# A change to a kernel

A Trainium2 kernel in raw Bass. Each change is traced through the code before it is run; then its result is given, and at the end why.

## The inputs

From the reference program:

~~~python
kernel_name = 'mk_conv_seq_d1_conv_nchw512_026e51'
_drawn_inputs = setup_inputs
def setup_inputs(seed: int = 0):
    np.random.seed(seed)
    _w = jnp.asarray
    def _rec_inputs():
        import jax
        import jax.numpy as jnp
        _gk = jax.random.key(seed)
        x = -0.000125 + 0.9999 * jax.random.normal(jax.random.fold_in(_gk, 1), (16, 512, 64, 64), jnp.float32)
        return x
    x = _rec_inputs()
    def _L0_conv_setup():
        import jax, jax.numpy as jnp
        import numpy as np
        B, C, H, W = (16, 512, 64, 64)
        CQ = C // 8
        NEG_INF = -1e+30
        key = jax.random.key(seed)
        ks = jax.random.split(key, 8)
        x = jax.random.normal(ks[0], (B, C, H, W), dtype=jnp.float32)
        Wq = jax.random.normal(ks[1], (CQ, C), dtype=jnp.float32) * 0.02
        bq = jnp.zeros((CQ,), dtype=jnp.float32)
        Wk = jax.random.normal(ks[2], (CQ, C), dtype=jnp.float32) * 0.02
        bk = jnp.zeros((CQ,), dtype=jnp.float32)
        Wv = jax.random.normal(ks[3], (C, C), dtype=jnp.float32) * 0.02
        bv = jnp.zeros((C,), dtype=jnp.float32)
        gamma = jnp.array([0.5], dtype=jnp.float32)
        return {'x': x, 'Wq': Wq, 'bq': bq, 'Wk': Wk, 'bk': bk, 'Wv': Wv, 'bv': bv, 'gamma': gamma}
    _L0_conv_all = _L0_conv_setup()
    _L0_conv_in = {k: v for k, v in _L0_conv_all.items() if k in ('Wq', 'bq', 'Wk', 'bk', 'Wv', 'bv', 'gamma', )}
    del _L0_conv_all
    return {
        "x": x,
        "L0_conv_Wq": _L0_conv_in["Wq"],
        "L0_conv_bq": _L0_conv_in["bq"],
        "L0_conv_Wk": _L0_conv_in["Wk"],
        "L0_conv_bk": _L0_conv_in["bk"],
        "L0_conv_Wv": _L0_conv_in["Wv"],
        "L0_conv_bv": _L0_conv_in["bv"],
        "L0_conv_gamma": _L0_conv_in["gamma"],
    }
def setup_inputs(seed=0):
    import zlib
    import numpy as np
    out = dict(_drawn_inputs(seed))
    spreads = {'L0_conv_bq': (0.0, 0.461), 'L0_conv_bk': (0.0, 0.8), 'L0_conv_bv': (0.0, 0.1)}
    factors = {}
    for name, (base, spread) in spreads.items():
        noise = np.random.default_rng([zlib.crc32(name.encode()), seed]).standard_normal(out[name].shape)
        drawn = base * np.exp(spread * noise) if base else spread * noise
        out[name] = jnp.asarray(drawn.astype(out[name].dtype))
    for name, factor in factors.items():
        out[name] = (out[name] * factor).astype(out[name].dtype)
    return out
~~~

## The kernel

This version passes the check below. Parts that the changes do not touch are left out, as marked.

~~~python
from contextlib import ExitStack
import concourse.bass as bass
from concourse import mybir
ALU = mybir.AluOpType
ACT = mybir.ActivationFunctionType
F32 = mybir.dt.float32
F32R = mybir.dt.float32r
F16 = mybir.dt.float16
I32 = mybir.dt.int32
AX_X = mybir.AxisListType.X
RMAX = bass.bass_isa.ReduceOp.max
P = 128
NEG_INF = -1e30
P_SCALE = 2.0 ** 12
V_EXP = 14
MANT = 1 << 23
def criss_cross(nc, x, wqk_t, bqk, wv_t, wv, bv, gamma, out):
    B, C, H, W = x.shape
    CH = C // P
    CQ = wqk_t.shape[1] // 2
    HALF = H // 2
    PIX = H * W
    assert CQ == 64 and H == W == 64 and C == CH * P and bqk.shape[0] == P
    UNITS = 8
    ROWS = HALF // UNITS
    SPLITS = HALF // 2
    GROUPS = HALF // 4
    SET = 8
    SETS = HALF // SET
    APPLY = [("row", g) for g in range(SETS)] + [("col", g) for g in range(SETS)]
    TILES = SET * len(APPLY)
    COL_FROM = HALF
    QUARTER = H // 4
    EXP_AT = 5
    EARLY = 2
    ALL_SPLITS = 2 * SPLITS - EARLY // 2
    QK_SLOTS = 4
    RING = 7
    BEHIND_V = [("col", 0), ("x", 0), ("col", 1), ("x", 1), ("col", 2), ("col", 3), ("x", 2), ("col", 4), ("col", 5),
                ("x", 3), ("col", 6)] + [("col", n) for n in range(RING, HALF // 2)] + \
        [("x", 4), ("x", 5), ("x", 6)]
    STORES = [(0, 0), (1, 0), (1, 1), (1, 2), (1, 3), (0, 1), ("x", 7), (0, 2), (0, 3)] + \
        [(c, q) for c in (2, 3) for q in range(4)]
    POOL_QK = (0, 4, 8, 12)
    AHEAD = 3
    SETS_AT = (24, 28)
    TURN_LATE = 1
    EARLY_AMAX = 1
    STATS = 12
    AMAX_STEPS = UNITS + 5
    PITCH = HALF + 2
    v_dram = nc.dram_tensor("v_dram", (2, H, PITCH, 2 * C), F16, kind="Internal").ap()
    with ExitStack() as ctx:
        def sb(name, shape, dt):
            return ctx.enter_context(nc.sbuf_tensor(name, shape, dt))
        def sem(name):
            return ctx.enter_context(nc.semaphore(name))
        wv_hi = sb("wv_hi", [P, CH, C], F32R)
        wv_lo = sb("wv_lo", [P, CH, C], F32R)
        wqk_hi = sb("wqk_hi", [P, CH, P], F32R)
        wqk_lo = sb("wqk_lo", [P, CH, P], F32R)
        wqk_whole = sb("wqk_whole", [P, CH, P], F32)
        split_lo = sb("split_lo", [P, 2, 2, CH, P], F32R)
        pt = sb("pt", [P, 2, 2, SET, P], F16)
        ident = sb("ident", [P, P], F32)
        own = sb("own", [P, 64], F32)
# ... lines 67 to 76 left out
        l1_all = sb("l1_all", [P, 1], F32)
        amax_u = sb("amax_u", [P, UNITS], F32)
        amax_p = sb("amax_p", [P, 32], F32)
        amax_lanes = sb("amax_lanes", [32, P], F32)
        amax_top = sb("amax_top", [32, 1], F32)
        bound = sb("bound", [P, 1], F32)
        expo = sb("expo", [P, 1], I32)
        v_mul = sb("v_mul", [P, 1], F32)
        v_inv = sb("v_inv", [P, 1], F32)
        out_mul = sb("out_mul", [P, 1], F32)
# ... lines 87 to 90 left out
        mj_col = sb("mj_col", [P, HALF], F32)
        r_row = sb("r_row", [P, HALF], F32)
        def shared(*tensors):
            made = []
            for name, shape, dt in tensors[:-1]:
                with nc.sbuf_tensor(name, shape, dt) as t:
                    made.append(t)
            name, shape, dt = tensors[-1]
            return made + [sb(name, shape, dt)]
        pt_whole, split_hi = shared(("pt_whole", [P, 2, SET, 64], F32), ("split_hi", [P, 2, 2, CH, P], F32R))
        pt_first, queries, v_ring = shared(("pt_first", [P, 2, SET, 64], F32), ("queries", [CQ, PIX], F32),
                                           ("v_ring", [P, RING, 2, CH, 2 * P], F16))
        more_hi, s_row = shared(("more_hi", [P, 2, 2, CH, P], F32R), ("s_row", [P, HALF, 64], F32))
        more_lo, s_col = shared(("more_lo", [P, 2, 2, CH, P], F32R), ("s_col", [P, HALF, 64], F32))
        with nc.sbuf_tensor("before_weights", [P, CH * PIX - 2 * CH * C], F32), \
                nc.sbuf_tensor("wv_t_sb", [P, CH, C], F32) as wv_t_sb, \
                nc.sbuf_tensor("wv_sb", [P, CH, C], F32) as wv_sb:
            pass
        xs, v_rows, keys, q_cols = [None] * 2, [None] * 2, [None] * 2, [None] * 2
        for region in (1, 0):
            m = 1 - region
            with nc.sbuf_tensor(f"keys{m}", [CQ, PIX], F32) as keys[m], \
                    nc.sbuf_tensor(f"q_cols{m}", [CQ, HALF, P], F32) as q_cols[m]:
# ... lines 114 to 116 left out
        def v_tile(m, t):
            row = HALF * (t % 2) + t - t % 2
            return ap(v_rows[m][:, 0, row, :], [(2 * H * W, CH), (1, 2 * P)])
        ps = ctx.enter_context(nc.psum_tensor("ps", [P, 8, 512], F32))
        S_BANK, V_BANK, QK_BANK, PT_BANK = 0, 4, 6, 4
        V_BANKS, S_BANKS = 4, 4
        OUT_BANKS = (0, 1, 2, 3, 6, 7)
        OUTS = len(OUT_BANKS)
        w_loaded = sem("w_loaded")
        w_rest_loaded = sem("w_rest_loaded")
        w_split = sem("w_split")
        consts = sem("consts")
        ident_zero = sem("ident_zero")
        ident_made = sem("ident_made")
        own_step = sem("own_step")
# ... lines 132 to 134 left out
        hi_split = sem("hi_split")
        lo_split = sem("lo_split")
        lo_split_pool = sem("lo_split_pool")
        qk_mm = sem("qk_mm")
# ... lines 139 to 145 left out
        scale_step = sem("scale_step")
# ... lines 147 to 149 left out
        v_mm = sem("v_mm")
# ... lines 151 to 160 left out
        added = sem("added")
        def ap(base, dims):
            return bass.AP(base.tensor, base.offset, [base.ap[0], *[list(d) for d in dims]])
        def x_rows(m, r, n):
            return ap(xs[m][:, 0, r, :], [(HALF * W, 2 * CH), (1, n * W)])
        def x_tiles(m, j):
            return ap(xs[m][:, 0, 2 * j, :], [(W, 2), (HALF * W, 2 * CH), (1, W)])
        def rows_of(s):
            return s if s < SPLITS else s - SPLITS + EARLY // 2
        def split_for_v(t):
            return 0 if t < EARLY else SPLITS + (t - EARLY) // 2
        def slot(part, s):
            if s < SPLITS and s % QK_SLOTS >= 2:
                return {"hi": more_hi, "lo": more_lo}[part][:, s % 2]
            return {"hi": split_hi, "lo": split_lo}[part][:, rows_of(s) % 2]
        def by_row(split):
            return split.rearrange("p r c (a w) -> p r (c a) w", a=2)
        def unit_pixels(part, i):
            return part[:, ROWS * P * i:ROWS * P * (i + 1)]
        def by_parity(part, i):
            return unit_pixels(part, i).rearrange("p (r e j) -> p r e j", e=2, j=HALF)
        def col_keys(t, part):
            return ap(part[:, 2 * t:2 * t + 1], [(W, H), (1, 2)])
        def unit_pairs(t, b, m, i):
            chans = t[b].rearrange("(c p) h w -> p c h w", p=P)
            rows = [slice(a * HALF + ROWS * i, a * HALF + ROWS * (i + 1)) for a in range(2)]
            return [(chans[:, :, r, :].rearrange("p c h w -> p c (h w)"),
                     xs[m][:, :, r, :].rearrange("p c h w -> p c (h w)")) for r in rows]
        def over_line(stats):
            return stats[:].unsqueeze(2).to_broadcast([P, HALF, 64])
        def v_bank(t):
            return ps[:, V_BANK + t % V_BANKS, :].rearrange("p (c n) -> p c n", n=P)
        def pt_bank(g):
            return S_BANK + g if g < 2 else PT_BANK + g % 2
        def transposed(g, a, k):
            pairs = ps[64 * k:64 * k + 64, pt_bank(g), 64 * a:64 * a + 1]
            return ap(pairs, [(P, SET // 2), (1, HALF), (HALF, 2)] if g < SETS else [(P, SET // 2), (2, HALF), (1, 2)])
        def placed(g, part, a, k):
            pairs = pt[64 * a:64 * a + 64, g % 2, part].rearrange("p (i k) n -> p i k n", k=2)
            return pairs[:, :, k, 64 * a:64 * a + 64].rearrange("p i (j e) -> p i j e", e=2)
        def whole(g):
            return pt_first[:, g] if g < 2 else pt_whole[:, g % 2]
        def placed_whole(g, a, k):
            return whole(g)[64 * a:64 * a + 64].rearrange("p (i k) (j e) -> p i k j e", k=2, e=2)[:, :, k]
        def is_split(s):
            return s >= SPLITS or s % 2 == 0
        def by_pool(s):
            return is_split(s) and (s >= SPLITS or s in POOL_QK)
        def by_vector(s):
            return is_split(s) and not by_pool(s)
        DVE_SPLITS = sum(by_vector(s) for s in range(ALL_SPLITS))
        POOL_SPLITS = sum(by_pool(s) for s in range(ALL_SPLITS))
        HI_SPLITS = DVE_SPLITS + POOL_SPLITS
        def wait_hi_split(eng, b, s):
            eng.wait_ge(hi_split, b * HI_SPLITS + sum(is_split(r) for r in range(s + 1)))
        def wait_lo_split(eng, b, s):
            if by_pool(s):
                n = sum(by_pool(r) for r in range(s + 1))
                eng.wait_ge(lo_split_pool, b * POOL_SPLITS + n)
            else:
                n = sum(by_vector(r) for r in range(s + 1))
                eng.wait_ge(lo_split, b * DVE_SPLITS + n)
        def split_low(eng, b, m, s):
            wait_hi_split(eng, b, s)
            if s < SPLITS:
                eng.wait_ge(x_loaded[s // 2], b * 32 + 32)
            slot_free(eng, b, s)
            eng.tensor_tensor(by_row(slot("lo", s)), x_tiles(m, rows_of(s)), by_row(slot("hi", s)).bitcast(F32),
                              ALU.subtract).then_inc(lo_split_pool if by_pool(s) else lo_split, 1)
        def slot_free(eng, b, s):
            if s < QK_SLOTS:
                return
            j = rows_of(s)
            if s == QK_SLOTS:
                eng.wait_ge(v_mm, b * HALF + EARLY)
            elif s < SPLITS:
                eng.wait_ge(qk_mm, b * SPLITS + s - QK_SLOTS + 1)
            elif j <= 2:
                eng.wait_ge(qk_mm, b * SPLITS + SPLITS - QK_SLOTS + j % 2 + 1)
            else:
                eng.wait_ge(v_mm, b * HALF + 2 * j - 2)
        block = ctx.enter_context(nc.Block())
        @block.sync
        def _(sp):
            def load(b, m, i):
                for src, dst in unit_pairs(x, b, m, i):
                    sp.dma_start(dst, src).then_inc(x_loaded[i], 16)
            sp.dma_start(wqk_whole[:], wqk_t.rearrange("(c p) n -> p c n", p=P)).then_inc(w_loaded, 16)
            sp.dma_start(bqk_sb[:], bqk).then_inc(w_loaded, 16)
            sp.dma_start(wv_t_sb[:], wv_t.rearrange("(c p) n -> p c n", p=P)).then_inc(w_loaded, 16)
            load(0, 0, 0)
            sp.dma_start(gamma_sb[:], gamma).then_inc(w_rest_loaded, 16)
            sp.dma_start(bv_sb[:], bv).then_inc(w_rest_loaded, 16)
            sp.dma_start(wv_sb[:], wv.rearrange("(c p) n -> p c n", p=P)).then_inc(w_rest_loaded, 16)
            for i in range(1, UNITS):
                load(0, 0, i)
            def column_tiles(b, n):
                if n >= RING:
                    sp.wait_ge(out_mm, b * TILES + COL_FROM + 2 * (n - RING) + 2)
                sp.dma_start(v_ring[:, n % RING].rearrange("p t c s -> p (t c s)"),
                             v_dram[:, :, 2 * n:2 * n + 2, :].rearrange("a h t c -> (a h) (t c)")
                             ).then_inc(col_loaded[n % RING], 16)
            def next_unit(b, m, i):
                sp.wait_ge(out_mm, b * TILES + ROWS * (i + 1))
                load(b + 1, 1 - m, i)
            def store(b, m, c, q):
                rows = slice(QUARTER * q, QUARTER * (q + 1))
                chans = out[b].rearrange("(c p) h w -> c p h w", p=P)
                sp.dma_start(chans[c, :, rows, :].rearrange("p h w -> p (h w)"),
                             xs[m][:, c, rows, :].rearrange("p h w -> p (h w)")).then_inc(stored[c][q], 16)
            def image(b, m, following):
                for t in range(HALF):
                    sp.wait_ge(v_hi, b * HALF + t + 1)
                    sp.wait_ge(v_lo, b * HALF + t + 1)
                    for a in range(2):
                        for side in range(2):
                            first = 64 * a + side
                            sp.dma_start(v_dram[side, 2 * t + a, 0:HALF, :].rearrange("w (c s) -> w c s", c=CH),
                                         v_tile(m, t)[first:first + W - side:2]).then_inc(v_stored, 16)
                sp.wait_ge(v_stored, b * (HALF * 64) + HALF * 64)
                sp.wait_ge(pt_lo, b * len(APPLY) + 2)
                for what, n in BEHIND_V:
                    if what == "col":
                        column_tiles(b, n)
                    elif following:
                        next_unit(b, m, n)
                sp.wait_ge(added, b * TILES + TILES)
                for what, n in STORES:
                    if what == "x" and following:
                        next_unit(b, m, n)
                    elif what != "x":
                        store(b, m, what, n)
            if B > 2:
                with sp.Fori(0, B - 2, 2) as b:
                    for m in range(2):
                        image(b + m, m, True)
            image(B - 2, 0, True)
            image(B - 1, 1, False)
            for q in range(4):
                sp.wait_ge(stored[0][q], 16 * B + 16)
            for c in range(1, CH):
                sp.wait_ge(stored[c][0], 64 * B + 16)
        @block.tensor
        def _(pe):
            pe.wait_ge(w_split, 4)
            pe.wait_ge(consts, 4)
            pe.wait_ge(ident_made, 1)
            def products(dst, chunks):
                for c, (lh, ll, rh, rl) in enumerate(chunks):
                    pe.matmul(dst, lh, rh, start=(c == 0), stop=False)
                    pe.matmul(dst, lh, rl, start=False, stop=False)
                    last = pe.matmul(dst, ll, rh, start=False, stop=(c == CH - 1))
                return last
            def split_ready(b, s):
                wait_hi_split(pe, b, s)
                wait_lo_split(pe, b, s)
            def v_tiles(b, start, end):
                for t in range(start, end):
                    hi, lo = (slot(part, split_for_v(t))[:, t % 2] for part in ("hi", "lo"))
                    if t % 2 == 0:
                        split_ready(b, split_for_v(t))
                    if t >= V_BANKS:
                        pe.wait_ge(v_lo, b * HALF + t - V_BANKS + 1)
                    elif t >= V_BANKS - 2:
                        pe.wait_ge(q_made, b * UNITS + UNITS - (V_BANKS - 1 - t))
                        pe.wait_ge(k_made, b * UNITS + UNITS - (V_BANKS - 1 - t))
                    last = products(ps[:, V_BANK + t % V_BANKS, :],
                                    [(hi[:, c], lo[:, c], wv_hi[:, c], wv_lo[:, c]) for c in range(CH)])
                    last.then_inc(v_mm, 1)
            def image(b, m):
                for s in range(SPLITS):
# ... lines 332 to 339 left out
                    else:
                        pe.wait_ge(x_loaded[s // 2], b * 32 + 32)
                        for c in range(CH):
                            chunk = ap(xs[m][:, c, 2 * s, :], [(W, 2), (HALF * W, 2), (1, W)])
                            last = pe.matmul(dst, wqk_whole[:, c], chunk, start=(c == 0), stop=(c == CH - 1))
                    last.then_inc(qk_mm, 1)
                    if s == 0:
                        v_tiles(b, 0, EARLY)
                for n in range(2 * GROUPS):
                    if n < GROUPS:
                        pe.wait_ge(q_made, b * UNITS + n + 1)
# ... lines 351 to 353 left out
                    if n >= S_BANKS:
                        pe.wait_ge(s_out, b * 2 * GROUPS + n - S_BANKS + 1)
                    for k in range(4):
                        t = 4 * (n % GROUPS) + k
# ... lines 358 to 364 left out
                def transposes(g):
                    kind, n = APPLY[g]
                    src = s_row if kind == "row" else s_col
                    if g in (2, 3):
                        pe.wait_ge(v_lo, b * HALF + HALF - V_BANKS + g % 2 + 1)
                    for k in range(SET // 2):
                        t = SET * n + 2 * k
                        last = pe.transpose(ps[:, pt_bank(g), P * k:P * k + P],
                                            src[:, t:t + 2, :].rearrange("p k u -> p (k u)"), ident[:])
                    last.then_inc(pt_mm, 1)
                v_tiles(b, EARLY, SETS_AT[0])
                pe.wait_ge(probs, b * 2 + 1)
                transposes(0)
                v_tiles(b, *SETS_AT)
# ... lines 379 to 418 left out
        def _(act):
            act.wait_ge(w_loaded, 16 * 3)
            act.activation(wqk_hi[:], wqk_whole[:], ACT.Copy).then_inc(w_split, 1)
            act.activation(wv_hi[:], wv_t_sb[:], ACT.Copy).then_inc(w_split, 1)
            def split(b, m, s):
                if s < SPLITS and s % 2 == 0:
                    act.wait_ge(x_loaded[s // 2], b * 32 + 32)
                slot_free(act, b, s)
                act.activation(by_row(slot("hi", s)), x_tiles(m, rows_of(s)), ACT.Copy).then_inc(hi_split, 1)
            def image(b, m):
                for s in range(AHEAD):
                    if is_split(s):
                        split(b, m, s)
                for i in range(UNITS):
                    for s in (2 * i + AHEAD, 2 * i + AHEAD + 1):
                        if s < SPLITS + 2 and is_split(s):
                            split(b, m, s)
                    act.wait_ge(qk_mm, b * SPLITS + 2 * i + 2)
                    act.activation(by_parity(queries, i),
                                   ap(ps[0:CQ, QK_BANK + i % 2, 0:1], [(W, 2 * ROWS), (1, 2), (2, HALF)]),
                                   ACT.Identity, bias=bqk_sb[0:CQ, :]).then_inc(q_made, 1)
                for n in range(2 * GROUPS):
                    act.wait_ge(s_mm, b * 2 * GROUPS + n + 1)
                    dst = s_row if n < GROUPS else s_col
                    half_step, step = (64, 1) if n < GROUPS else (1, 2)
                    for a in range(2):
                        src = ap(ps[64 * a:64 * a + 64, S_BANK + n % S_BANKS, half_step * a:half_step * a + 1],
                                 [(P, 4), (step, 64)])
                        t = 4 * (n % GROUPS)
                        last = act.activation(dst[64 * a:64 * a + 64, t:t + 4, :], src, ACT.Copy)
                    last.then_inc(s_out, 1)
                def probabilities_out(g):
                    act.wait_ge(pt_mm, b * len(APPLY) + g + 1)
                    if g >= 2:
                        act.wait_ge(out_mm, b * TILES + SET * (g - 1))
                        act.wait_ge(pt_lo, b * len(APPLY) + g - 1)
                    for semaphore, dst in ((pt_hi, lambda a, k: placed(g, 0, a, k)),
                                           (pt_out, lambda a, k: placed_whole(g, a, k))):
                        for k in range(2):
                            for a in range(2):
                                last = act.activation(dst(a, k), transposed(g, a, k), ACT.Copy)
                        last.then_inc(semaphore, 1)
                act.wait_ge(scale_step, b * 4 + 3)
                for c in (2, 3):
                    act.wait_ge(stored[c][0], b * 64 + 16)
                for j in range(SPLITS):
                    for t in (2 * j, 2 * j + 1):
                        act.wait_ge(v_mm, b * HALF + t + 1)
                        act.activation(v_tile(m, t)[:, :, 0:P], v_bank(t), ACT.Copy,
                                       scale=v_mul[:, 0:1]).then_inc(v_hi, 1)
                    if 1 <= j < SPLITS - 2:
                        split(b, m, split_for_v(2 * j + 4))
                    if 2 * j in SETS_AT:
                        probabilities_out(SETS_AT.index(2 * j))
                    if j % 2 == 1:
                        wait_lo_split(act, b, split_for_v(2 * j))
                        for c in range(CH):
                            place = ap(xs[m][:, c, ROWS * (j // 2), :], [(HALF * W, 2), (1, ROWS * W)])
                            last = act.activation(place, place, ACT.Identity, bias=gbv[:, c:c + 1])
                        last.then_inc(biased, 1)
                    if j in (EXP_AT, EXP_AT + 1):
                        n = j - EXP_AT
                        act.wait_ge(shifted, b * 2 + n + 1)
                        s = (s_row, s_col)[n]
                        act.activation(s[:], s[:], ACT.Exp).then_inc(exped, 1)
                for g in range(2, len(APPLY)):
                    probabilities_out(g)
                act.wait_ge(pt_lo, b * len(APPLY) + len(APPLY))
# ... lines 487 to 490 left out
        def _(dve):
            dve.memset(pt[:], 0.0).then_inc(consts, 1)
            dve.memset(amax_p[:], 0.0).then_inc(consts, 1)
            dve.memset(neg_inf[:], NEG_INF).then_inc(consts, 1)
            dve.wait_ge(w_loaded, 16 * 3)
            dve.wait_ge(w_split, 2)
            dve.tensor_tensor(wqk_lo[:], wqk_whole[:], wqk_hi[:].bitcast(F32), ALU.subtract).then_inc(w_split, 1)
            dve.tensor_tensor(wv_lo[:], wv_t_sb[:], wv_hi[:].bitcast(F32), ALU.subtract).then_inc(w_split, 1)
            dve.wait_ge(w_rest_loaded, 16 * 3)
            dve.tensor_reduce(l1[:], wv_sb[:], AX_X, ALU.add, apply_absolute_value=True).then_inc(l1_step, 1)
            dve.wait_ge(l1_step, 1)
            dve.tensor_reduce(l1p[:], l1[:], AX_X, ALU.max).then_inc(l1_step, 1)
            dve.tensor_scalar(gbv[:], bv_sb[:], gamma_sb[:, 0:1], None, ALU.mult).then_inc(consts, 1)
            dve.tensor_scalar(gsc[:], gamma_sb[:], 1.0 / P_SCALE, None, ALU.mult).then_inc(l1_step, 1)
            dve.wait_ge(l1_step, 4)
            dve.wait_ge(own_step, 4)
            dve.wait_ge(consts, 4)
            def swap(dst, src):
                for q, r in ((0, 0), (1, 2), (2, 1), (3, 3)):
                    last = dve.transpose(dst[32 * r:32 * r + 32, :], src[32 * q:32 * q + 32, :])
                return last
            def image(b, m):
                def split_next(s):
                    if s < SPLITS and by_vector(s):
                        split_low(dve, b, m, s)
                def step(n):
                    dve.wait_ge(stat, b * STATS + n)
                def amax_of_unit(i):
                    dve.wait_ge(x_loaded[i], b * 32 + 32)
                    dve.tensor_reduce(amax_u[:, i:i + 1], x_rows(m, ROWS * i, ROWS), mybir.AxisListType.XY, ALU.max,
                                      apply_absolute_value=True).then_inc(amax_step, 1)
# ... lines 522 to 544 left out
                dve.tensor_scalar(mj_row[0:32, :], amax_top[:].to_broadcast([32, 32]), 1.0, None,
                                  ALU.mult).then_inc(amax_step, 1)
                dve.wait_ge(amax_step, b * AMAX_STEPS + UNITS + 4)
                for q in range(4):
                    last = dve.transpose(mj_col[32 * q:32 * q + 32, :], mj_row[0:32, :])
                last.then_inc(amax_step, 1)
                dve.wait_ge(amax_step, b * AMAX_STEPS + UNITS + 5)
                dve.tensor_scalar(bound[:], mj_col[:, 0:1], l1_all[:, 0:1], 2.0 ** -90, ALU.mult,
                                  ALU.max).then_inc(scale_step, 1)
                dve.wait_ge(scale_step, b * 4 + 1)
                dve.tensor_scalar(expo[:], bound[:].bitcast(I32), 0x7F800000, None,
                                  ALU.bitwise_and).then_inc(scale_step, 1)
                dve.wait_ge(scale_step, b * 4 + 2)
                dve.tensor_scalar(v_inv[:].bitcast(I32), expo[:], float(-V_EXP * MANT), None, ALU.add)
                dve.tensor_scalar(v_mul[:].bitcast(I32), expo[:], -1.0, float((254 + V_EXP) * MANT), ALU.mult,
                                  ALU.add).then_inc(scale_step, 1)
                dve.wait_ge(scale_step, b * 4 + 3)
                dve.tensor_scalar(out_mul[:], v_inv[:], gsc[:, 0:1], None, ALU.mult).then_inc(scale_step, 1)
                for j in range(SPLITS):
                    for t in (2 * j, 2 * j + 1):
                        if t == 0:
                            dve.wait_ge(s_out, b * 2 * GROUPS + 2 * GROUPS)
                        dve.wait_ge(v_hi, b * HALF + t + 1)
                        dve.scalar_tensor_tensor(out=v_tile(m, t)[:, :, P:2 * P], in0=v_bank(t),
                                                 scalar=v_mul[:, 0:1], in1=v_tile(m, t)[:, :, 0:P], op0=ALU.mult,
                                                 op1=ALU.subtract).then_inc(v_lo, 1)
                    if j == 0:
                        dve.tensor_reduce(m_row[:], s_row[:], AX_X, ALU.max).then_inc(stat, 1)
                    if j == 1:
                        dve.copy_predicated(s_col[:], ap(own[:], [(0, HALF), (1, 64)]).bitcast(I32),
# ... lines 575 to 588 left out
                    if j == EXP_AT + 2:
# ... lines 590 to 600 left out
                        step(11)
                        swap(mj_col, mj_row).then_inc(stat, 1)
                        step(12)
                    if j in (EXP_AT + 3, EXP_AT + 4):
                        s, r = ((s_row, mj_row), (s_col, mj_col))[j - EXP_AT - 3]
                        dve.tensor_tensor(s[:], s[:], over_line(r), ALU.mult).then_inc(probs, 1)
                dve.wait_ge(biased, b * UNITS + UNITS)
                dve.wait_ge(scale_step, b * 4 + 4)
                for t in range(HALF):
                    dve.wait_ge(out_mm, b * TILES + t + 1)
                    place = x_rows(m, t, 1)
                    sums = ps[:, OUT_BANKS[t % OUTS], :].rearrange("p (c n) -> p c n", n=W)
                    dve.scalar_tensor_tensor(out=place, in0=sums, scalar=out_mul[:, 0:1], in1=place,
                                             op0=ALU.mult, op1=ALU.add).then_inc(added, 1)
                dve.wait_ge(added, b * TILES + COL_FROM)
                for t in range(0, HALF, 2):
# ... lines 617 to 626 left out
        def _(pool):
# ... lines 628 to 645 left out
            def wait(semaphore, value, n):
                pool.wait_ge(semaphore, value)
                pool.tensor_tensor(tick[:, n:n + 1], zero[:], zero[:], ALU.add)
            def image(b, m):
                def turn_q(i):
                    pool.wait_ge(q_made, b * UNITS + i + 1)
                    if i == 0:
                        pool.wait_ge(stored[1][0], b * 64 + 16)
                    for a in range(2):
                        src = ap(queries[:, ROWS * P * i + W * a:ROWS * P * i + W * a + 1],
                                 [(P, ROWS), (HALF, 2), (1, HALF)])
                        dst = ap(q_cols[m][:, 0, HALF * a + ROWS * i:HALF * a + ROWS * i + 1],
                                 [(1, ROWS), (64, 2), (P, HALF)])
                        last = pool.tensor_tensor(dst, src, ap(zero[0:CQ], [(0, ROWS), (0, 2), (0, HALF)]), ALU.add)
                    last.then_inc(q_turned, 1)
                def split_next(s):
                    if by_pool(s) and s < SPLITS + 2:
                        split_low(pool, b, m, s)
                for s in range(AHEAD):
                    split_next(s)
                for i in range(UNITS):
                    split_next(2 * i + AHEAD)
                    split_next(2 * i + AHEAD + 1)
                    if i >= TURN_LATE:
                        turn_q(i - TURN_LATE)
                for i in range(UNITS - TURN_LATE, UNITS):
                    turn_q(i)
                for s in range(SPLITS + 2, ALL_SPLITS):
                    split_low(pool, b, m, s)
                for g in range(len(APPLY)):
                    if g == 0:
                        pool.wait_ge(lo_split_pool, (b + 1) * POOL_SPLITS)
                    pool.wait_ge(pt_hi, b * len(APPLY) + g + 1)
                    pool.wait_ge(pt_out, b * len(APPLY) + g + 1)
                    for a in range(2):
                        half = slice(64 * a, 64 * a + 64)
                        high, low = (pt[half, g % 2, part, :, half] for part in range(2))
                        last = pool.tensor_tensor(low, whole(g)[half], high, ALU.subtract)
                    last.then_inc(pt_lo, 1)
# ... lines 685 to 687 left out
_OUT = ((16, 512, 64, 64), "float32")
def kernel(x, L0_conv_Wq, L0_conv_bq, L0_conv_Wk, L0_conv_bk, L0_conv_Wv, L0_conv_bv, L0_conv_gamma):
# ... lines 690 to 704 left out
    args = [nc.dram_tensor(name, a.shape, mybir.dt.from_np(a.dtype), kind="ExternalInput").ap()
            for name, a in arrays.items()]
    shape, dtype = _OUT
    args.append(nc.dram_tensor("out_dram", shape, mybir.dt.from_np(np.dtype(dtype)), kind="ExternalOutput").ap())
# ... lines 709 to 711 left out
~~~

## The check

Each version is built for the chip and then run in the instruction-level simulator with its race detector on. The run must end, and the outputs must be finite and agree with the reference within bounds. A version can fail by a data race, a semaphore race, a deadlock, NaN or inf, wrong values, a read of memory that it has not written, or a refusal by the build. The simulator fills memory that was never written with NaN and refuses most reads of bytes that still belong to an earlier tile. The race detector takes semaphore waits and drains, with what follows from them, as order. Queue order serves between TensorE's matmuls and transposes, except in the row-tile case below; on another engine it does not order a compute instruction's write after an earlier compute instruction's read, whatever the distance. It also counts as data races, when nothing orders them, two engines on one PSUM bank and 32-partition quadrant, reads included; two matmuls from different row tiles of one tiling mode into one bank and quadrant; and two Pool instructions in which different Q7 cores both read or both write the same 16 partitions, the cores being counted from each operand's start partition. A wait on an engine's compute instruction covers its earlier compute instructions. Most reads of SBUF or PSUM bytes last written under another tensor's name are refused, padding included.

## Change 1, to the kernel above

~~~diff
--- before.py
+++ after.py
@@ -32,8 +32,8 @@
     COL_FROM = HALF
     QUARTER = H // 4
     EXP_AT = 5
-    EARLY = 2
-    ALL_SPLITS = 2 * SPLITS - EARLY // 2
+    ALL_SPLITS = 2 * SPLITS
+    TOP = 14
     QK_SLOTS = 4
     RING = 7
     BEHIND_V = [("col", 0), ("x", 0), ("col", 1), ("x", 1), ("col", 2), ("col", 3), ("x", 2), ("col", 4), ("col", 5),
@@ -45,7 +45,9 @@
     AHEAD = 3
     SETS_AT = (24, 28)
     TURN_LATE = 1
-    EARLY_AMAX = 1
+    EARLY_AMAX = 5
+    SPLITS_AT = GROUPS + 4
+    SCALE_STEPS = 9
     STATS = 12
     AMAX_STEPS = UNITS + 5
     PITCH = HALF + 2
@@ -55,12 +57,11 @@
             return ctx.enter_context(nc.sbuf_tensor(name, shape, dt))
         def sem(name):
             return ctx.enter_context(nc.semaphore(name))
-        wv_hi = sb("wv_hi", [P, CH, C], F32R)
-        wv_lo = sb("wv_lo", [P, CH, C], F32R)
+        wv_hi = sb("wv_hi", [P, CH, C], F16)
+        wv_lo = sb("wv_lo", [P, CH, C], F16)
         wqk_hi = sb("wqk_hi", [P, CH, P], F32R)
         wqk_lo = sb("wqk_lo", [P, CH, P], F32R)
         wqk_whole = sb("wqk_whole", [P, CH, P], F32)
-        split_lo = sb("split_lo", [P, 2, 2, CH, P], F32R)
         pt = sb("pt", [P, 2, 2, SET, P], F16)
         ident = sb("ident", [P, P], F32)
         own = sb("own", [P, 64], F32)
@@ -80,6 +81,11 @@
         amax_lanes = sb("amax_lanes", [32, P], F32)
         amax_top = sb("amax_top", [32, 1], F32)
         bound = sb("bound", [P, 1], F32)
+        x_top, x_expo = sb("x_top", [P, 1], F32), sb("x_expo", [P, 1], I32)
+        x_mul, x_inv = sb("x_mul", [P, 1], F32), sb("x_inv", [P, 1], F32)
+        w_top, w_expo = sb("w_top", [P, 1], F32), sb("w_expo", [P, 1], I32)
+        w_mul, w_inv = sb("w_mul", [P, 1], F32), sb("w_inv", [P, 1], F32)
+        v_raw = sb("v_raw", [P, 1], F32)
         expo = sb("expo", [P, 1], I32)
         v_mul = sb("v_mul", [P, 1], F32)
         v_inv = sb("v_inv", [P, 1], F32)
@@ -97,7 +103,9 @@
                     made.append(t)
             name, shape, dt = tensors[-1]
             return made + [sb(name, shape, dt)]
-        pt_whole, split_hi = shared(("pt_whole", [P, 2, SET, 64], F32), ("split_hi", [P, 2, 2, CH, P], F32R))
+        half_lo, split_lo = shared(("half_lo", [P, 2, 2, CH, P], F16), ("split_lo", [P, 2, 2, CH, P], F32R))
+        pt_whole, half_hi, split_hi = shared(("pt_whole", [P, 2, SET, 64], F32), ("half_hi", [P, 2, 2, CH, P], F16),
+                                             ("split_hi", [P, 2, 2, CH, P], F32R))
         pt_first, queries, v_ring = shared(("pt_first", [P, 2, SET, 64], F32), ("queries", [CQ, PIX], F32),
                                            ("v_ring", [P, RING, 2, CH, 2 * P], F16))
         more_hi, s_row = shared(("more_hi", [P, 2, 2, CH, P], F32R), ("s_row", [P, HALF, 64], F32))
@@ -125,6 +133,8 @@
         w_loaded = sem("w_loaded")
         w_rest_loaded = sem("w_rest_loaded")
         w_split = sem("w_split")
+        wv_step = sem("wv_step")
+        x_scaled = sem("x_scaled")
         consts = sem("consts")
         ident_zero = sem("ident_zero")
         ident_made = sem("ident_made")
@@ -166,15 +176,19 @@
         def x_tiles(m, j):
             return ap(xs[m][:, 0, 2 * j, :], [(W, 2), (HALF * W, 2 * CH), (1, W)])
         def rows_of(s):
-            return s if s < SPLITS else s - SPLITS + EARLY // 2
+            return s % SPLITS
         def split_for_v(t):
-            return 0 if t < EARLY else SPLITS + (t - EARLY) // 2
+            return SPLITS + t // 2
         def slot(part, s):
             if s < SPLITS and s % QK_SLOTS >= 2:
                 return {"hi": more_hi, "lo": more_lo}[part][:, s % 2]
-            return {"hi": split_hi, "lo": split_lo}[part][:, rows_of(s) % 2]
+            if s >= SPLITS:
+                return {"hi": half_hi, "lo": half_lo}[part][:, s % 2]
+            return {"hi": split_hi, "lo": split_lo}[part][:, s % 2]
         def by_row(split):
             return split.rearrange("p r c (a w) -> p r (c a) w", a=2)
+        def by_line(half):
+            return half.rearrange("p c (a w) -> p (c a) w", a=2)
         def unit_pixels(part, i):
             return part[:, ROWS * P * i:ROWS * P * (i + 1)]
         def by_parity(part, i):
@@ -205,7 +219,7 @@
         def is_split(s):
             return s >= SPLITS or s % 2 == 0
         def by_pool(s):
-            return is_split(s) and (s >= SPLITS or s in POOL_QK)
+            return is_split(s) and (s > SPLITS or s in POOL_QK)
         def by_vector(s):
             return is_split(s) and not by_pool(s)
         DVE_SPLITS = sum(by_vector(s) for s in range(ALL_SPLITS))
@@ -225,18 +239,23 @@
             if s < SPLITS:
                 eng.wait_ge(x_loaded[s // 2], b * 32 + 32)
             slot_free(eng, b, s)
-            eng.tensor_tensor(by_row(slot("lo", s)), x_tiles(m, rows_of(s)), by_row(slot("hi", s)).bitcast(F32),
-                              ALU.subtract).then_inc(lo_split_pool if by_pool(s) else lo_split, 1)
+            if s < SPLITS:
+                done = eng.tensor_tensor(by_row(slot("lo", s)), x_tiles(m, s), by_row(slot("hi", s)).bitcast(F32),
+                                         ALU.subtract)
+            else:
+                for r in range(2):
+                    done = eng.scalar_tensor_tensor(out=by_line(slot("lo", s)[:, r]), in0=x_rows(m, 2 * rows_of(s) + r, 1),
+                                                    scalar=x_mul[:, 0:1], in1=by_line(slot("hi", s)[:, r]),
+                                                    op0=ALU.mult, op1=ALU.subtract)
+            done.then_inc(lo_split_pool if by_pool(s) else lo_split, 1)
         def slot_free(eng, b, s):
             if s < QK_SLOTS:
                 return
             j = rows_of(s)
-            if s == QK_SLOTS:
-                eng.wait_ge(v_mm, b * HALF + EARLY)
-            elif s < SPLITS:
+            if s < SPLITS:
                 eng.wait_ge(qk_mm, b * SPLITS + s - QK_SLOTS + 1)
-            elif j <= 2:
-                eng.wait_ge(qk_mm, b * SPLITS + SPLITS - QK_SLOTS + j % 2 + 1)
+            elif j < 2:
+                eng.wait_ge(qk_mm, b * SPLITS + SPLITS - QK_SLOTS + 1)
             else:
                 eng.wait_ge(v_mm, b * HALF + 2 * j - 2)
         block = ctx.enter_context(nc.Block())
@@ -302,7 +321,7 @@
                 sp.wait_ge(stored[c][0], 64 * B + 16)
         @block.tensor
         def _(pe):
-            pe.wait_ge(w_split, 4)
+            pe.wait_ge(w_split, 2)
             pe.wait_ge(consts, 4)
             pe.wait_ge(ident_made, 1)
             def products(dst, chunks):
@@ -343,8 +362,6 @@
                             chunk = ap(xs[m][:, c, 2 * s, :], [(W, 2), (HALF * W, 2), (1, W)])
                             last = pe.matmul(dst, wqk_whole[:, c], chunk, start=(c == 0), stop=(c == CH - 1))
                     last.then_inc(qk_mm, 1)
-                    if s == 0:
-                        v_tiles(b, 0, EARLY)
                 for n in range(2 * GROUPS):
                     if n < GROUPS:
                         pe.wait_ge(q_made, b * UNITS + n + 1)
@@ -372,7 +389,8 @@
                         last = pe.transpose(ps[:, pt_bank(g), P * k:P * k + P],
                                             src[:, t:t + 2, :].rearrange("p k u -> p (k u)"), ident[:])
                     last.then_inc(pt_mm, 1)
-                v_tiles(b, EARLY, SETS_AT[0])
+                pe.wait_ge(wv_step, 5)
+                v_tiles(b, 0, SETS_AT[0])
                 pe.wait_ge(probs, b * 2 + 1)
                 transposes(0)
                 v_tiles(b, *SETS_AT)
@@ -419,25 +437,32 @@
         def _(act):
             act.wait_ge(w_loaded, 16 * 3)
             act.activation(wqk_hi[:], wqk_whole[:], ACT.Copy).then_inc(w_split, 1)
-            act.activation(wv_hi[:], wv_t_sb[:], ACT.Copy).then_inc(w_split, 1)
             def split(b, m, s):
                 if s < SPLITS and s % 2 == 0:
                     act.wait_ge(x_loaded[s // 2], b * 32 + 32)
                 slot_free(act, b, s)
-                act.activation(by_row(slot("hi", s)), x_tiles(m, rows_of(s)), ACT.Copy).then_inc(hi_split, 1)
+                if s < SPLITS:
+                    act.activation(by_row(slot("hi", s)), x_tiles(m, s), ACT.Copy).then_inc(hi_split, 1)
+                else:
+                    act.activation(by_row(slot("hi", s)), x_tiles(m, rows_of(s)), ACT.Copy,
+                                   scale=x_mul[:, 0:1]).then_inc(hi_split, 1)
             def image(b, m):
                 for s in range(AHEAD):
                     if is_split(s):
                         split(b, m, s)
                 for i in range(UNITS):
                     for s in (2 * i + AHEAD, 2 * i + AHEAD + 1):
-                        if s < SPLITS + 2 and is_split(s):
+                        if s < SPLITS and is_split(s):
                             split(b, m, s)
                     act.wait_ge(qk_mm, b * SPLITS + 2 * i + 2)
                     act.activation(by_parity(queries, i),
                                    ap(ps[0:CQ, QK_BANK + i % 2, 0:1], [(W, 2 * ROWS), (1, 2), (2, HALF)]),
                                    ACT.Identity, bias=bqk_sb[0:CQ, :]).then_inc(q_made, 1)
                 for n in range(2 * GROUPS):
+                    if n == SPLITS_AT:
+                        act.wait_ge(x_scaled, b + 1)
+                        for s in (SPLITS, SPLITS + 1):
+                            split(b, m, s)
                     act.wait_ge(s_mm, b * 2 * GROUPS + n + 1)
                     dst = s_row if n < GROUPS else s_col
                     half_step, step = (64, 1) if n < GROUPS else (1, 2)
@@ -458,7 +483,7 @@
                             for a in range(2):
                                 last = act.activation(dst(a, k), transposed(g, a, k), ACT.Copy)
                         last.then_inc(semaphore, 1)
-                act.wait_ge(scale_step, b * 4 + 3)
+                act.wait_ge(scale_step, b * SCALE_STEPS + 8)
                 for c in (2, 3):
                     act.wait_ge(stored[c][0], b * 64 + 16)
                 for j in range(SPLITS):
@@ -466,7 +491,7 @@
                         act.wait_ge(v_mm, b * HALF + t + 1)
                         act.activation(v_tile(m, t)[:, :, 0:P], v_bank(t), ACT.Copy,
                                        scale=v_mul[:, 0:1]).then_inc(v_hi, 1)
-                    if 1 <= j < SPLITS - 2:
+                    if j < SPLITS - 2:
                         split(b, m, split_for_v(2 * j + 4))
                     if 2 * j in SETS_AT:
                         probabilities_out(SETS_AT.index(2 * j))
@@ -493,9 +518,8 @@
             dve.memset(amax_p[:], 0.0).then_inc(consts, 1)
             dve.memset(neg_inf[:], NEG_INF).then_inc(consts, 1)
             dve.wait_ge(w_loaded, 16 * 3)
-            dve.wait_ge(w_split, 2)
+            dve.wait_ge(w_split, 1)
             dve.tensor_tensor(wqk_lo[:], wqk_whole[:], wqk_hi[:].bitcast(F32), ALU.subtract).then_inc(w_split, 1)
-            dve.tensor_tensor(wv_lo[:], wv_t_sb[:], wv_hi[:].bitcast(F32), ALU.subtract).then_inc(w_split, 1)
             dve.wait_ge(w_rest_loaded, 16 * 3)
             dve.tensor_reduce(l1[:], wv_sb[:], AX_X, ALU.add, apply_absolute_value=True).then_inc(l1_step, 1)
             dve.wait_ge(l1_step, 1)
@@ -503,6 +527,18 @@
             dve.tensor_scalar(gbv[:], bv_sb[:], gamma_sb[:, 0:1], None, ALU.mult).then_inc(consts, 1)
             dve.tensor_scalar(gsc[:], gamma_sb[:], 1.0 / P_SCALE, None, ALU.mult).then_inc(l1_step, 1)
             dve.wait_ge(l1_step, 4)
+            dve.tensor_scalar(w_top[:], l1_all[:], 2.0 ** -90, None, ALU.max).then_inc(wv_step, 1)
+            dve.wait_ge(wv_step, 1)
+            dve.tensor_scalar(w_expo[:], w_top[:].bitcast(I32), 0x7F800000, None, ALU.bitwise_and).then_inc(wv_step, 1)
+            dve.wait_ge(wv_step, 2)
+            dve.tensor_scalar(w_inv[:].bitcast(I32), w_expo[:], float(-TOP * MANT), None, ALU.add)
+            dve.tensor_scalar(w_mul[:].bitcast(I32), w_expo[:], -1.0, float((254 + TOP) * MANT), ALU.mult,
+                              ALU.add).then_inc(wv_step, 1)
+            dve.wait_ge(wv_step, 3)
+            dve.tensor_scalar(wv_hi[:], wv_t_sb[:], w_mul[:, 0:1], None, ALU.mult).then_inc(wv_step, 1)
+            dve.wait_ge(wv_step, 4)
+            dve.scalar_tensor_tensor(out=wv_lo[:], in0=wv_t_sb[:], scalar=w_mul[:, 0:1], in1=wv_hi[:], op0=ALU.mult,
+                                     op1=ALU.subtract).then_inc(wv_step, 1)
             dve.wait_ge(own_step, 4)
             dve.wait_ge(consts, 4)
             def swap(dst, src):
@@ -549,16 +585,27 @@
                     last = dve.transpose(mj_col[32 * q:32 * q + 32, :], mj_row[0:32, :])
                 last.then_inc(amax_step, 1)
                 dve.wait_ge(amax_step, b * AMAX_STEPS + UNITS + 5)
+                dve.tensor_scalar(x_top[:], mj_col[:, 0:1], 2.0 ** -90, None, ALU.max).then_inc(scale_step, 1)
                 dve.tensor_scalar(bound[:], mj_col[:, 0:1], l1_all[:, 0:1], 2.0 ** -90, ALU.mult,
                                   ALU.max).then_inc(scale_step, 1)
-                dve.wait_ge(scale_step, b * 4 + 1)
+                dve.wait_ge(scale_step, b * SCALE_STEPS + 2)
+                dve.tensor_scalar(x_expo[:], x_top[:].bitcast(I32), 0x7F800000, None,
+                                  ALU.bitwise_and).then_inc(scale_step, 1)
                 dve.tensor_scalar(expo[:], bound[:].bitcast(I32), 0x7F800000, None,
                                   ALU.bitwise_and).then_inc(scale_step, 1)
-                dve.wait_ge(scale_step, b * 4 + 2)
-                dve.tensor_scalar(v_inv[:].bitcast(I32), expo[:], float(-V_EXP * MANT), None, ALU.add)
-                dve.tensor_scalar(v_mul[:].bitcast(I32), expo[:], -1.0, float((254 + V_EXP) * MANT), ALU.mult,
+                dve.wait_ge(scale_step, b * SCALE_STEPS + 4)
+                dve.tensor_scalar(x_mul[:].bitcast(I32), x_expo[:], -1.0, float((254 + TOP) * MANT), ALU.mult,
+                                  ALU.add).then_inc(x_scaled, 1)
+                split_low(dve, b, m, SPLITS)
+                dve.tensor_scalar(x_inv[:].bitcast(I32), x_expo[:], float(-TOP * MANT), None,
                                   ALU.add).then_inc(scale_step, 1)
-                dve.wait_ge(scale_step, b * 4 + 3)
+                dve.tensor_scalar(v_inv[:].bitcast(I32), expo[:], float(-V_EXP * MANT), None,
+                                  ALU.add).then_inc(scale_step, 1)
+                dve.tensor_scalar(v_raw[:].bitcast(I32), expo[:], -1.0, float((254 + V_EXP) * MANT), ALU.mult,
+                                  ALU.add).then_inc(scale_step, 1)
+                dve.wait_ge(scale_step, b * SCALE_STEPS + 7)
+                dve.tensor_scalar(v_mul[:], v_raw[:], x_inv[:, 0:1], w_inv[:, 0:1], ALU.mult,
+                                  ALU.mult).then_inc(scale_step, 1)
                 dve.tensor_scalar(out_mul[:], v_inv[:], gsc[:, 0:1], None, ALU.mult).then_inc(scale_step, 1)
                 for j in range(SPLITS):
                     for t in (2 * j, 2 * j + 1):
@@ -605,7 +652,7 @@
                         s, r = ((s_row, mj_row), (s_col, mj_col))[j - EXP_AT - 3]
                         dve.tensor_tensor(s[:], s[:], over_line(r), ALU.mult).then_inc(probs, 1)
                 dve.wait_ge(biased, b * UNITS + UNITS)
-                dve.wait_ge(scale_step, b * 4 + 4)
+                dve.wait_ge(scale_step, b * SCALE_STEPS + 9)
                 for t in range(HALF):
                     dve.wait_ge(out_mm, b * TILES + t + 1)
                     place = x_rows(m, t, 1)
@@ -659,7 +706,7 @@
                         last = pool.tensor_tensor(dst, src, ap(zero[0:CQ], [(0, ROWS), (0, 2), (0, HALF)]), ALU.add)
                     last.then_inc(q_turned, 1)
                 def split_next(s):
-                    if by_pool(s) and s < SPLITS + 2:
+                    if by_pool(s) and s < SPLITS:
                         split_low(pool, b, m, s)
                 for s in range(AHEAD):
                     split_next(s)
@@ -670,7 +717,7 @@
                         turn_q(i - TURN_LATE)
                 for i in range(UNITS - TURN_LATE, UNITS):
                     turn_q(i)
-                for s in range(SPLITS + 2, ALL_SPLITS):
+                for s in range(SPLITS + 1, ALL_SPLITS):
                     split_low(pool, b, m, s)
                 for g in range(len(APPLY)):
                     if g == 0:
~~~

### Trace

1. Hunks in order.
   - Constants: `EARLY` goes, `ALL_SPLITS = 2 * SPLITS` = 32, `TOP = 14`, `EARLY_AMAX` 1→5, `SPLITS_AT` = 12, `SCALE_STEPS` = 9.
   - Buffers: `wv_hi`/`wv_lo` become F16. `half_lo` shares with `split_lo`; `half_hi` shares with `pt_whole` and `split_hi`. Nine [P,1] scalars are new.
   - Semaphores: `wv_step` and `x_scaled`.
   - Helpers: `rows_of`, `split_for_v`, `slot`, `by_line`, `by_pool`, `split_low`, `slot_free`.
   - PE: waits `w_split` 2 and `wv_step` 5; V tiles 0 and 1 move behind the scores.
   - ACT: splits 16 and 17 at n = 12, scaled by `x_mul`; `scale_step` waits renumbered.
   - DVE: scaled weight split, new scale chain, `split_low` for 16.
   - Pool: splits 17..31.

2. Space. `wv_hi` and `wv_lo` were 4·512·4 = 8 KiB each and are now 4 KiB each. The halves live inside shared places and the scalars are tiny, so the total shrinks.

3. Weight chain. `w_split` gets ACT 1 and DVE 2; DVE waits 1, PE waits 2. `wv_step` gets `w_top` 1, `w_expo` 2, `w_mul` 3, `wv_hi` 4, `wv_lo` 5. Each reader waits for its producer: 1, 2, 3, 4, and PE 5. `w_inv` has no increment but precedes `w_mul`, so wait 3 covers it. The first read of `l1_all` follows `dve.wait_ge(l1_step, 4)`; its writer is in left-out lines, and the old `bound` read stood behind the same wait.

4. Is `wv_t_sb` overwritten before its later reads? The weights sit at 48–64 KiB of a 64 KiB place. The lines assigning `xs` and `v_rows` are left out. The first V write is ACT's `v_hi`, behind `scale_step` 8, which DVE posts after `wv_lo` completes (wait 4 orders `wv_hi`; the wait on a later DVE instruction covers `wv_lo`). `xs[1]` is loaded only behind `out_mm`. `keys[0]` and `q_cols[0]` take 16 KiB each, 32 KiB together, short of 48 KiB if they start the same place. No printed write reaches the weights early.

5. Magnitudes. With exponent field E, `w_mul` is (268−E)·2^23, that is 2^(14−e). An entry is at most l1 < 2^(e+1), so the product stays below 2^15, inside fp16. The constant 268·2^23 exceeds int32, but the Vector ALU computes in fp32 and only the final result is converted; for E near 130 that is 138·2^23, exact. For x near 5.5, e = 2 and `x_mul` = 2^12, maximum below 2^15. Weights near 0.02 with l1 near 8 become about 40, residual about 0.02, well represented. Hi plus lo keeps about 22 bits, three products accumulate in fp32. `v_mul = v_raw * x_inv * w_inv` undoes both factors with powers of two. Values hold.

6. Scale counts per image: `x_top` 1, `bound` 2, `x_expo` 3, `expo` 4, `x_inv` 5, `v_inv` 6, `v_raw` 7, `v_mul` 8, `out_mul` 9. Waits are 2, 4, 7, ACT 8, DVE 9. All match, and the stride is 9.
   `x_mul` is posted on `x_scaled`. DVE itself reads it in `split_low(16)`, after `wait_hi_split` 16, which ACT posts only after `act.wait_ge(x_scaled, b + 1)`. That wait is needed, since the Trainium skill ("VectorE: DVE Perf Modes") says the DRAIN does not make a same-engine read-after-write safe. It exists transitively.

7. Can image b+1 rewrite `x_mul` while Pool still reads it? Pool's last reader is split 31. ACT at j = 15 runs `wait_lo_split(act, b, 31)` before `biased`, and DVE waits `biased` for all 8. ACT's own scaled copies precede that. Ordered.

8. Split counts. Vector handles 2, 6, 10, 14, 16: five. Pool handles 0, 4, 8, 12, 17..31: nineteen. `HI_SPLITS` = 24. ACT issues 8 even ones, then 16 and 17, then `split_for_v(2j+4)` = 18+j for j = 0..13, up to 31: 24. Pool issues `range(17, 32)`: 15. Increment orders match the prefixes.

9. Slots. `half_hi` covers 4 KiB, exactly `split_hi[:, 0]`; even s below 16 always uses index 0. Its last tenant is s = 12; `slot_free` for 16 and 17 waits `qk_mm` b·16+13, matmul 12 done. PE had waited for both its parts, so Pool's read of hi is covered as well. Split 18 waits `v_mm` 2 (tiles 0 and 1, same slot as 16). Middle: split 24, j = 8, waits 14, and the previous tenant 22 feeds tiles 12 and 13. Last: 31 waits 28, tenant 29 feeds 26 and 27. For s = 4, `qk_mm` ≥ 1 now suffices because no V tile uses slot 0 any more.

10. Names. `pt_whole` is written for g ≥ 2, after ACT's loop has seen `v_mm` 32. Next image's `split_hi` follows ACT's final `pt_lo` wait. `split_lo` at s = 0 waits for the hi copy, issued after those. `pt_first` holds g 0 and 1 elsewhere. Each half slot is written whole before reading.

11. In-place bias. At j = 1 ACT writes rows 0–3 of both halves. Split 17's Pool read is waited for directly. Split 16's read is on DVE; ACT has waited `v_mm` for t = 0, which PE ran after `lo_split` 16. The amax reads precede `x_scaled`.

12. Deadlock around n = 12? ACT waits `x_scaled`, which depends on amax and loads, not on later scores; the DVE unit work is left out but printed order puts it before the scale chain. DVE then waits for hi 16, which ACT issues at once. ACT returns to scores, PE to V tiles, and `if t == 0` finds `s_out` 16. `EARLY_AMAX` has its use in left-out lines; `amax_of_unit` waits only on `x_loaded`, posted by loads of the previous image, and its step total is unchanged. No cycle is visible.

13. PSUM. Tiles 0 and 1 use banks 4 and 5, now later than before; tile 2 uses bank 6 after `q_made` and `k_made` 7, tile 3 bank 7 after 8. Tile 4 waits `v_lo` 1. ACT and DVE reads of a bank are ordered by `v_hi`. Old PT reads in banks 4 and 5 precede ACT's splits of this image.

14. Shapes and legality. `x_rows(m, 2j+r, 1)` is [P, 8, 64]; `by_line` gives [P, 8, 64]; rows reach 31. `hi[:, c]` is [P,128] F16 against `wv_hi[:, c]` [P,512] F16, one bank. The fresh instruction on Pool is `scalar_tensor_tensor` with a [P,1] scalar, SBUF only. The Trainium skill documents elementwise work on GPSIMD but does not say whether this particular form is accepted there; this stays the main uncertainty. Pool's visibility of `x_mul` comes through `hi_split` 17.

15. Weighing. No printed line gives a race, miscount or cycle. The riskiest new access is the split 16/17 write of `half_hi` over `split_hi`, closed by `qk_mm` ≥ b·16+13. Residual risk lies in the Pool form and in the left-out amax lines. The forecast is a pass.

Verdict before the run: it passes the check (chance of passing: 73 in 100).

### Result

The version was refused by the build.

~~~text
ValueError: I-13711: Engine Pool is invalid for TensorScalarPtr instruction. Must be DVE. A scalar_tensor_tensor runs only on the Vector engine (DVE), and the compiler refuses the program. Use nc.vector.scalar_tensor_tensor
  line 673, in criss_cross: @block.gpsimd
  line 734, in _: image(b + n, n % 2)
  line 721, in image: split_low(pool, b, m, s)
  line 247, in split_low: done = eng.scalar_tensor_tensor(out=by_line(slot("lo", s)[:, r]), in0=x_rows(m, 2 * rows_of(s) + r, 1),
~~~

## Trying a fix

The message refuses `scalar_tensor_tensor` on Pool: the form is for the Vector engine only. `split_low` takes its engine as `eng`, and for `s >= SPLITS` change 1 made it issue this instruction. The Pool loop over `range(SPLITS + 1, ALL_SPLITS)` calls it with `pool` for splits 17 to 31; step 14 left that form open. Only split 16 was given to `dve`. A repair has to form `x * x_mul - hi` on a legal engine. Pool `tensor_tensor` instructions would need an fp32 scratch between multiply and subtract, so the Vector engine takes all sixteen. Split 17 goes beside 16, and split `18 + j` follows the two low V parts of iteration `j`, matching ACT's order. `by_pool` must then keep only `POOL_QK`, so that waits and totals follow. The other printed Pool computations use `tensor_tensor`.

~~~diff
--- before.py
+++ after.py
@@ -220,5 +220,5 @@
             return s >= SPLITS or s % 2 == 0
         def by_pool(s):
-            return is_split(s) and (s > SPLITS or s in POOL_QK)
+            return is_split(s) and s in POOL_QK
         def by_vector(s):
             return is_split(s) and not by_pool(s)
@@ -597,5 +597,6 @@
                 dve.tensor_scalar(x_mul[:].bitcast(I32), x_expo[:], -1.0, float((254 + TOP) * MANT), ALU.mult,
                                   ALU.add).then_inc(x_scaled, 1)
-                split_low(dve, b, m, SPLITS)
+                for s in (SPLITS, SPLITS + 1):
+                    split_low(dve, b, m, s)
                 dve.tensor_scalar(x_inv[:].bitcast(I32), x_expo[:], float(-TOP * MANT), None,
                                   ALU.add).then_inc(scale_step, 1)
@@ -616,4 +617,6 @@
                                                  scalar=v_mul[:, 0:1], in1=v_tile(m, t)[:, :, 0:P], op0=ALU.mult,
                                                  op1=ALU.subtract).then_inc(v_lo, 1)
+                    if j < SPLITS - 2:
+                        split_low(dve, b, m, split_for_v(2 * j + 4))
                     if j == 0:
                         dve.tensor_reduce(m_row[:], s_row[:], AX_X, ALU.max).then_inc(stat, 1)
@@ -718,6 +721,4 @@
                 for i in range(UNITS - TURN_LATE, UNITS):
                     turn_q(i)
-                for s in range(SPLITS + 1, ALL_SPLITS):
-                    split_low(pool, b, m, s)
                 for g in range(len(APPLY)):
                     if g == 0:
~~~

Pool keeps four splits and the Vector engine issues 20 in prefix order: 2, 6, 10, 14, then 16 to 31. Split `18 + j` waits for ACT's high part, issued before ACT's later waits in that iteration; tile `2j + 2` already has split `17 + j`, so no cycle appears. Space is unchanged. ACT's wait for split 31 still protects `x_mul` and `half_hi`. Left-out amax lines and faults hidden by the refusal are the remaining risk. Chance of passing: 77 in 100.

The patched version passed the check.

The pass confirms that with the scaled low halves on the Vector engine the build accepts the program and the check finds nothing else; the version was not run on a chip. The patch cures the fault for the check. It gives up Pool's share of the scaled splits: on the Vector engine, 17 now follows 16 inside the scale chain, and 18 to 31 stand among the low V parts. Broadcasting `x_mul` into Pool `tensor_tensor` steps is another possible repair.

## Why change 1 failed

The rule that decides the case comes from the build's message: a `scalar_tensor_tensor` is accepted on the Vector engine only, whatever its operands. Before the change `split_low` issued a `tensor_tensor` for every split, which both of its callers may issue, so passing the engine as `eng` was harmless.

On a chip. The build refuses this version, so no program exists and nothing reaches a chip.

The trace in hindsight. Step 14 reached the right instruction, "The fresh instruction on Pool is `scalar_tensor_tensor` with a [P,1] scalar", checked its memory and shapes, and left engine legality as "the main uncertainty". Step 15 treated that as residual risk and forecast a pass, with nothing printed in support of the form on Pool.

The printed code gave a warning. Every Pool compute instruction shown before the change is a `tensor_tensor`; even the plain copy in `turn_q` adds `zero`. Every `scalar_tensor_tensor` shown before the change is on `dve`. That contrast suggests the limit without proving it.

The counts of step 8 hold for the failing version: 24 high splits, five Vector and nineteen Pool low splits. The patched version keeps the 24 and has twenty Vector and four Pool low splits. Its pass shows no fault in the rest of the change as patched.

To carry over. When a helper that takes the engine as a parameter gets a different instruction, list each engine that calls it and settle that the instruction is legal on each one; here `scalar_tensor_tensor` is accepted on DVE only, so the work has to move there or be written in a form that Pool accepts.
